# A change to a kernel

A Trainium2 kernel in raw Bass. Each change is traced through the code before it is run; then its result is given, and at the end why.

## The inputs

From the reference program:

~~~python
kernel_name = 'mk_perceiver_d1_seqx_r4_8a0a61'
~~~

The reference program's inputs, by name, type and shape:

~~~text
x: float32 [8, 64, 256]
ctx_1024: float32 [8, 1024, 256]
L0_xattn_Wq: float32 [256, 256]
L0_xattn_Wkv: float32 [32, 256]
L0_xattn_Wc: float32 [256, 256]
L0_attn_wq: float32 [1024, 256]
L0_attn_wk: float32 [1024, 256]
L0_attn_wv: float32 [1024, 256]
L0_attn_wo: float32 [256, 1024]
L0_ffn_rW1: float32 [128, 256]
L0_ffn_rb1: float32 [128]
L0_ffn_ln_g: float32 [128]
L0_ffn_ln_b: float32 [128]
L0_ffn_rW2: float32 [8, 128]
L0_ffn_rb2: float32 [8]
L0_ffn_qW: float32 [8, 256, 256]
L0_ffn_qb: float32 [8, 256]
L0_ffn_kW: float32 [8, 256, 256]
L0_ffn_kb: float32 [8, 256]
L0_ffn_vW: float32 [8, 256, 256]
L0_ffn_vb: float32 [8, 256]
L0_ffn_oW: float32 [8, 256, 256]
L0_ffn_ob: float32 [8, 256]
~~~

## The kernel

This version passes the check below. Parts that the changes do not touch are left out, as marked.

~~~python
from contextlib import ExitStack
import concourse.bass as bass
from concourse import mybir
F32 = mybir.dt.float32
U32 = mybir.dt.uint32
ALU = mybir.AluOpType
ACT = mybir.ActivationFunctionType
AX = mybir.AxisListType
P = 128
EPS = 1e-5
NORM_GROUPS = [(0, 1, 2, 3), (0, 1), (2, 3), (0, 1), (2, 3), (0, 1, 2, 3)]
class Tile:
    def __init__(self, c, i=None, first=0):
        self.c, self.i = c, i
        self.n = first + c if i is None else 8 * i + (first + c)
        self.two = c % 2
        self.t = c % 4
        self.weights = (c // 4) % 2
        self.expert = c // 4 if i is None else 2 * i + c // 4
    def count(self, per_tile, extra=0):
        return self.n * per_tile + extra
def wait(eng, sem, value):
    if isinstance(value, int) and value <= 0:
        return
    eng.wait_ge(sem, value)
# ... lines 26 to 28 left out
def build(nc, A):
    x_d, out_d = A["x"], A["out"]
    NT, D, H = 4, 256, 16
    B, L, M = A["ctxT"].shape[0], 64, A["ctxT"].shape[3]
    NE = A["w_qkv"].shape[0]
    C = D // P
    HP = H // 2
    CORE0 = NT
    LAST = NT * NE
    ctx = ExitStack()
    with ctx:
        def sb(name, shape, dt=F32):
# ... lines 41 to 49 stand in the diff
        pair_mask = const[:, 136:138]
        causal = const[:, 138:202]
        iota = const[:, 202:210]
        minus_half = const[:, 210:214]
        row_base = sb("row_base", [P, NT], U32)
        xres = sb("xres", [P, NT, D])
        xn = sb("xn", [P, NT, D])
        xnT = sb("xnT", [P, C, NT * P])
# ... lines 58 to 62 left out
        q2T = big[:, 0:8 * 512].rearrange("p (h n) -> p h n", h=HP)
        k2blk = big[:, 4096:12288].rearrange("p (h b j k) -> p h b j k", h=HP, b=B, j=2)
        v2 = big[:, 12288:16384].rearrange("p (b h d) -> p b h d", b=B, h=HP)
        w1q = sb("w1q", [P, C, D])
        w1kv = sb("w1kv", [P, C, 32])
        w1kr = sb("w1kr", [P, C, 8, 16])
# ... lines 69 to 72 left out
        rows = sb("rows", [P, NT], U32)
        mem = sb("mem", [P, NT, D])
        memT = sb("memT", [P, 2, C, P])
        w2q = sb("w2q", [P, C, 1024])
        w2k = sb("w2k", [P, C, 1024])
        w2v = sb("w2v", [P, C, 1024])
        w2o = sb("w2o", [P, HP, D])
        O2T = sb("O2T", [P, 2, HP, P])
# ... lines 81 to 86 left out
        hid = sb("hid", [P, NT, P])
# ... lines 88 to 103 left out
        qkT = sb("qkT", [P, 2, 2 * C, P])
# ... lines 105 to 111 left out
        recip = sb("recip", [P, 2, H])
# ... lines 113 to 117 left out
        ld_mem = [sem(f"ld_mem{t}") for t in range(NT)]
# ... lines 119 to 124 left out
        ln_done = sem("ln_done")
        xT_made, xT_copied = sem("xT_made"), sem("xT_copied")
        x_added = sem("x_added")
        q1_made, q1_copied = sem("q1_made"), sem("q1_copied")
        match_made, match_max, match_read = sem("match_made"), sem("match_max"), sem("match_read")
        rows_ready = sem("rows_ready")
        memT_made, memT_copied = sem("memT_made"), sem("memT_copied")
        kv1_made, k1_copied, v1_copied = sem("kv1_made"), sem("k1_copied"), sem("v1_copied")
# ... lines 133 to 137 left out
        sub_done = sem("sub_done")
        exp_done = sem("exp_done")
        sum_done = sem("sum_done")
        recip_done, r_ready = sem("recip_done"), sem("r_ready")
        p_ready = sem("p_ready")
# ... lines 143 to 149 stand in the diff
        o2_made, o2_act, o2_dve = sem("o2_made"), sem("o2_act"), sem("o2_dve")
        y2_made = sem("y2_made")
        h_made, hT_made, hT_copied, l_made = sem("h_made"), sem("hT_made"), sem("hT_copied"), sem("l_made")
        r_chain, r_exp_in, r_exp = sem("r_chain"), sem("r_exp_in"), sem("r_exp")
        h_ready, hid_normed = sem("h_ready"), sem("hid_normed")
        gates_ready, gT_made, gT_copied = sem("gates_ready"), sem("gT_made"), sem("gT_copied")
        y_all = sem("y_all")
        final_ready = sem("final_ready")
        def k_of(T, shared):
# ... lines 159 to 164 stand in the diff
            sp.dma_start(xres[:, :, :], x_d.rearrange("(t p) d -> p t d", p=P)).then_inc(ld["x"], 16)
            sp.dma_start(const[:, :], A["const"]).then_inc(ld["const"], 16)
# ... lines 167 to 172 stand in the diff
                    sp.dma_start(w1c[:, :, :], A["w1c"]).then_inc(ld["w1"], 16)
            for t, (name, dst) in enumerate((("w2q", w2q), ("w2k", w2k), ("w2v", w2v), ("w2o", w2o))):
                sp.wait_ge(ld_mem[t], 16)
                sp.dma_start(dst[:, :, :], A[name]).then_inc(ld[name], 16)
            sp.dma_start(rw1[:, :, :], A["rw1"]).then_inc(ld["router"], 16)
            sp.dma_start(rw2[:, :], A["rw2"]).then_inc(ld["router"], 16)
            for dst, name in ((rb1, "rb1"), (lng, "ln_g"), (lnb, "ln_b"), (rb2, "rb2")):
                sp.dma_start(dst[:, :], A[name].partition_broadcast(P)).then_inc(ld["router"], 16)
            sp.dma_start(ob[:, :], A["ob"]).then_inc(ld["ob"], 16)
            def load_expert(e, par, before):
                wait(sp, qk_made, 4 * before)
                wait(sp, v_made, 4 * before)
                sp.dma_start(wqkv[:, par, :], row_of(A["w_qkv"], e)).then_inc(ld_wqkv[par], 16)
                wait(sp, v_copied, 4 * before)
                sp.dma_start(vb[:, par, :], row_of(A["vb"], e).unsqueeze(0).partition_broadcast(P)).then_inc(ld_vb[par], 16)
# ... lines 188 to 202 left out
        def _(pe):
            mm = nc.tensor.matmul
# ... lines 205 to 215 left out
            def core_transposes(T):
                pe.wait_ge(p_ready, T.count(1, 1))
                for half in range(2):
                    wait(pe, pT_copied, T.count(2, half - 1))
                    for j in range(4):
                        p = 4 * half + j
                        last = nc.tensor.transpose(
                            bank[2 + half][:, j * P:(j + 1) * P],
                            E[:, T.two, 2 * p:2 * p + 2].rearrange("p h k -> p (h k)"), ident)
                    last.then_inc(pT_made, 1)
            def core_heads(T, v_sem, v_count):
                pe.wait_ge(pT_copied, T.count(2, 2))
                pe.wait_ge(v_sem, v_count)
                wait(pe, o_copied, T.count(1))
                for p in range(HP):
                    c, q = p // 4, 32 * (p % 4)
                    for b in range(2):
                        last = mm(bank[4][q:q + 32, c * P + 64 * b:c * P + 64 * b + 64], vblk[:, T.two, b, p, :],
# ... lines 234 to 248 stand in the diff
                    last = mm(bank[4 + m][:, :], w1q[:, c, m * P:(m + 1) * P], xnT[:, c, :],
                              start=(c == 0), stop=(c == C - 1))
                last.then_inc(q1_made, 1)
# ... lines 252 to 291 stand in the diff
                for c in range(C):
# ... lines 293 to 349 stand in the diff
                        for b in range(2):
                            last = mm(bank[half][64 * b:64 * b + 64, j * P:(j + 1) * P],
                                      q2T[:, 4 * half + j, t * P + 64 * b:t * P + 64 * b + 64],
                                      k2blk[:, 4 * half + j, 2 * t + b].rearrange("p j k -> p (j k)"),
                                      start=True, stop=True)
                    last.then_inc(s2_made, 1)
            def transposes2(t):
                pe.wait_ge(s2_p, t + 1)
                for half in range(2):
                    wait(pe, pT2_copied, 2 * t + half - 1)
                    for j in range(4):
                        p = 4 * half + j
                        last = nc.tensor.transpose(bank[2 + half][:, j * P:(j + 1) * P],
                                                   E[:, t % 2, 2 * p:2 * p + 2].rearrange("p h k -> p (h k)"), ident)
# ... lines 364 to 376 stand in the diff
                last.then_inc(o2_made, 1)
            def y2(t):
                pe.wait_ge(o2_act, 2 * t + 2)
                pe.wait_ge(o2_dve, 2 * t + 2)
                if t == 0:
                    pe.wait_ge(ld["w2o"], 16)
                for p in range(HP):
# ... lines 384 to 404 stand in the diff
                    last = mm(bank[4][:, t * P:(t + 1) * P], xnT[:, c, t * P:(t + 1) * P], rw1[:, c, :],
                              start=(c == 0), stop=(c == C - 1))
            last.then_inc(h_made, 1)
            def qk(T):
                if T.t == 0:
                    pe.wait_ge(ld_wqkv[T.weights], 16 * (T.c // 8 + 1) if T.i is None else 16 * T.i + 16 * (T.c // 8 + 1))
                wait(pe, qk_copied, T.n - CORE0)
# ... lines 412 to 417 left out
            def v(T):
                wait(pe, o_copied, T.n - 1)
# ... lines 420 to 441 left out
            def step(k, i=None, bounds=(0, LAST)):
# ... lines 443 to 455 left out
                if there(k - 2):
                    made = Tile(k, i, CORE0).n - CORE0
# ... lines 458 to 485 left out
        def _(act):
            def copy(dst, src):
                return nc.scalar.activation(dst, src, ACT.Copy)
            def act_kblk(T, k_sem, k_count, shared):
                act.wait_ge(k_sem, k_count)
                wait(act, s_made, T.count(2, -2))
                for h in range(8 - ACT_HEADS, 8):
                    last = nc.scalar.activation(kblk[:, T.two, :, :, h, :], k_of(T, shared), ACT.Copy,
                                                scale=head_mask[:, h:h + 1])
                last.then_inc(kblk_act, 1)
            def core_exp(T):
                for c in range(2):
                    act.wait_ge(sub_done, T.count(2, c + 1))
                    part = E[:, T.two, 8 * c:8 * c + 8].rearrange("p h k -> p (h k)")
                    nc.scalar.activation(part, part, ACT.Exp).then_inc(exp_done, 1)
            def core_copy_pT(T):
                wait(act, o_made, T.count(1, -1))
                for half in range(2):
                    act.wait_ge(pT_made, T.count(2, half + 1))
                    copy(PT[:, T.two, 4 * half:4 * half + 4].rearrange("p h q -> p (h q)"),
                         bank[2 + half][:, :]).then_inc(pT_copied, 1)
            def core_copy_o(T):
# ... lines 508 to 556 stand in the diff
                    part = E[:, t % 2, 8 * half:8 * half + 8].rearrange("p h k -> p (h k)")
                    nc.scalar.activation(part, part, ACT.Exp).then_inc(s2_exp, 1)
            def copy_pT2(t):
                wait(act, o2_made, 2 * (t - 1))
                for half in range(2):
# ... lines 562 to 581 stand in the diff
                wait(act, kblk_dve, T.count(1, -1))
                for j in range(2 * C):
                    last = nc.scalar.activation(qkT[:, T.two, j, :], bank[5][:, j * P:(j + 1) * P], ACT.Identity,
                                                bias=wqkv[:, T.weights, 3 * C * D + j:3 * C * D + j + 1])
                last.then_inc(qk_copied, 1)
            def step(k, i=None):
                def there(s):
                    return i is not None or 0 <= s < LAST
# ... lines 590 to 614 left out
        def _(pool):
            nc.gpsimd.memset(vblk[:, :, :, :, :], 0.0).then_inc(vblk_zero, 1)
            def root(group):
                ts = NORM_GROUPS[group]
                sl = slice(ts[0], ts[-1] + 1)
                pool.wait_ge(ln_mom, sum(len(g) for g in NORM_GROUPS[:group + 1]))
                nc.gpsimd.tensor_scalar(rstd[:, sl], moments[:, sl, 1], EPS, None, ALU.add).then_inc(ln_eps, 1)
                pool.wait_ge(ln_eps, group + 1)
                nc.gpsimd.tensor_tensor(rstd[:, sl], rstd[:, sl], minus_half[:, 0:len(ts)], ALU.pow)\
                  .then_inc(ln_rstd, 1)
            def scale(two, r, r_sem, r_count, done):
                pool.wait_ge(r_sem, r_count)
                nc.gpsimd.tensor_tensor(E[:, two], E[:, two], r[:, two, :].unsqueeze(2).to_broadcast([P, H, L]),
                                        ALU.mult).then_inc(done, 1)
            pool.wait_ge(ld["const"], 32)
            root(0)
# ... lines 631 to 646 stand in the diff
            root(3)
            root(4)
            def step(k, i=None):
                def there(s):
                    return i is not None or 0 <= s < LAST
# ... lines 652 to 663 left out
        @block.vector
        def _(dve):
# ... lines 666 to 680 stand in the diff
                dve.wait_ge(k_sem, k_count)
                wait(dve, s_made, T.count(2, -2))
                for h in range(8 - ACT_HEADS):
                    last = ve.tensor_scalar(kblk[:, T.two, :, :, h, :], k_of(T, shared), head_mask[:, h:h + 1], None,
                                            ALU.mult)
                last.then_inc(kblk_dve, 1)
            def core_softmax(T):
                for c in range(2):
                    dve.wait_ge(s_made, T.count(2, c + 1))
                    ve.tensor_reduce(mx[:, T.two, 8 * c:8 * c + 8], bank[c][:, :].rearrange("p (h k) -> p h k", h=8),
                                     AX.X, ALU.max).then_inc(max_done, 1)
                wait(dve, pT_made, T.count(2, -2))
                for c in range(2):
                    dve.wait_ge(max_done, T.count(2, c + 1))
                    ve.tensor_tensor(E[:, T.two, 8 * c:8 * c + 8], bank[c][:, :].rearrange("p (h k) -> p h k", h=8),
                                     bc(mx[:, T.two, 8 * c:8 * c + 8], L), ALU.subtract).then_inc(sub_done, 1)
            def core_sum(T, gated):
                wait(dve, p_ready, T.count(1, -1))
                for c in range(2):
                    dve.wait_ge(exp_done, T.count(2, c + 1))
                    ve.tensor_reduce(ssum[:, T.two, 8 * c:8 * c + 8], E[:, T.two, 8 * c:8 * c + 8], AX.X, ALU.add)\
                      .then_inc(sum_done, 1)
                dve.wait_ge(sum_done, T.count(2, 2))
                ve.reciprocal(recip[:, T.two], ssum[:, T.two]).then_inc(recip_done, 1)
                if gated:
                    dve.wait_ge(recip_done, T.count(1, 1))
                    e = T.expert
# ... lines 708 to 717 stand in the diff
                dve.wait_ge(match_read, t + 1)
                ve.tensor_tensor(rows[:, t:t + 1], top8i[:, t, 0:1], row_base[:, t:t + 1], ALU.add)\
                  .then_inc(rows_ready, 1)
            def copy_v1(t):
                dve.wait_ge(k1_copied, t + 1)
                wait(dve, o_made, t - 1)
                for h2 in range(2):
                    r = slice(64 * h2, 64 * h2 + 64)
# ... lines 726 to 780 stand in the diff
                    ve.tensor_reduce(mx[:, t % 2, hs], E[:, t % 2, hs], AX.X, ALU.max).then_inc(s2_max, 1)
                for half in range(2):
# ... lines 783 to 786 left out
            def sum2(t):
                wait(dve, s2_p, t - 1)
                for half in range(2):
                    hs = slice(8 * half, 8 * half + 8)
                    dve.wait_ge(s2_exp, 2 * t + half + 1)
# ... lines 792 to 817 stand in the diff
                ins.then_inc(r_chain, 1)
                dve.wait_ge(r_chain, links[0])
            dve.wait_ge(h_made, 1)
# ... lines 821 to 827 stand in the diff
              .then_inc(h_ready, 1)
            dve.wait_ge(l_made, 1)
            l_ps = bank[1][:, 0:NT * NE].rearrange("p (t e) -> p t e", t=NT)
            link(ve.tensor_tensor(logit[:, :, :], l_ps, rb2[:, :].unsqueeze(1).to_broadcast([P, NT, NE]), ALU.add))
# ... lines 832 to 886 left out
def kernel(**inputs):
# ... lines 888 to 894 left out
    x, ctx = g["x"], g["ctx_1024"]
# ... lines 896 to 922 left out
        packs.append(np.concatenate(parts, axis=1))
# ... lines 924 to 933 left out
    ], axis=1).astype(np.float32)
# ... lines 935 to 945 left out
~~~

## The check

Each version is built for the chip and then run in the instruction-level simulator with its race detector on. The run must end, and the outputs must be finite and agree with the reference within bounds. A version can fail by a data race, a semaphore race, a deadlock, NaN or inf, wrong values, a read of memory that it has not written, or a refusal by the build. The simulator fills memory that was never written with NaN and refuses most reads of bytes that still belong to an earlier tile.

## Change 1, to the kernel above

~~~diff
--- before.py
+++ after.py
@@ -41,9 +41,11 @@
             return ctx.enter_context(nc.sbuf_tensor(name, shape, dt))
         def sem(name):
             return ctx.enter_context(nc.semaphore(name))
-        bank = [ctx.enter_context(nc.psum_tensor(f"bank{i}", [P, 512], F32)) for i in range(6)]
-        match_banks = ctx.enter_context(nc.psum_tensor("bank67", [P, 1024], F32))
-        bank += [match_banks[:, 0:512], match_banks[:, 512:1024]]
+        pair_of_banks = [ctx.enter_context(nc.psum_tensor(f"banks{2 * i}{2 * i + 1}", [P, 1024], F32)) for i in range(4)]
+        bank = [pair_of_banks[i // 2][:, 512 * (i % 2):512 * (i % 2) + 512] for i in range(8)]
+        MATCH_PAIR = (3, 0, 1, 3)
+        KV_BANK = (5, 4, 5, 5)
+        PROJECTED = 12
         const = sb("const", [P, A["const"].shape[1]])
         ident = const[:, 0:128]
         head_mask = const[:, 128:136]
@@ -143,7 +145,8 @@
         pT_made, pT_copied = sem("pT_made"), sem("pT_copied")
         o_made, o_copied = sem("o_made"), sem("o_copied")
         y_made = sem("y_made")
-        p2_made, p2_act, p2_dve = sem("p2_made"), sem("p2_act"), sem("p2_dve")
+        p2_even, p2_odd = sem("p2_even"), sem("p2_odd")
+        p2_act, p2_dve = sem("p2_act"), sem("p2_dve")
         s2_made, s2_masked, s2_max, s2_sub, s2_exp, s2_sum, s2_recip, s2_p = (
             sem(f"s2_{n}") for n in ("made", "masked", "max", "sub", "exp", "sum", "recip", "p"))
         pT2_made, pT2_copied = sem("pT2_made"), sem("pT2_copied")
@@ -159,6 +162,15 @@
             if shared:
                 return qkT[:, T.two, C, :].rearrange("p (b k) -> p b k", b=2).unsqueeze(1).to_broadcast([P, C, 2, L])
             return qkT[:, T.two, C:2 * C].rearrange("p c (b k) -> p c b k", b=2)
+        def copied(n, source, copy, masked):
+            pair, j = n // PROJECTED, n % PROJECTED
+            if j >= HP:
+                return copy(v2[:, 4 * pair + j - HP].rearrange("p h d -> p (h d)"), source[:, :])
+            copy(q2T[:, j, D * pair:D * pair + D], source[:, 0:D])
+            for h2 in range(2):
+                last = masked(k2blk[:, j, 4 * pair:4 * pair + 4, h2, :], source[:, D:2 * D].rearrange("p (b k) -> p b k", b=4),
+                              pair_mask[:, h2:h2 + 1])
+            return last
         block = ctx.enter_context(nc.Block())
         @block.sync
         def _(sp):
@@ -167,6 +179,8 @@
             sp.dma_start(row_base[:, :], A["row_base"]).then_inc(ld["const"], 16)
             sp.dma_start(w1q[:, :, :], A["w1q"]).then_inc(ld["w1"], 16)
             for b in range(B):
+                if b == 6:
+                    sp.wait_ge(rows_ready, 1)
                 sp.dma_start(ctxT[:, b], A["ctxT"][b]).then_inc(ld_ctx[b], 16)
                 if b == 0:
                     sp.dma_start(w1kv[:, :, :], A["w1kv"]).then_inc(ld["w1"], 16)
@@ -234,15 +248,17 @@
                                   PT[:, T.two, p, 64 * b:64 * b + 64], start=True, stop=True,
                                   tile_position=(0, q))
                 last.then_inc(o_made, 1)
-            def transpose_xn(first):
-                for t in range(NT):
-                    pe.wait_ge(ln_done, first + t + 1)
+            def transpose_xn(norm, pair, into):
+                for t in (2 * pair, 2 * pair + 1):
+                    pe.wait_ge(ln_done, NT * norm + t + 1)
                     for c in range(C):
-                        last = nc.tensor.transpose(bank[t][:, c * P:(c + 1) * P], xn[:, t, c * P:(c + 1) * P], ident)
-                    last.then_inc(xT_made, 1)
+                        j = C * (t % 2) + c
+                        last = nc.tensor.transpose(into[:, j * P:(j + 1) * P], xn[:, t, c * P:(c + 1) * P], ident)
+                last.then_inc(xT_made, 1)
             pe.wait_ge(ld["const"], 32)
-            transpose_xn(0)
-            pe.wait_ge(xT_copied, NT)
+            for pair in range(2):
+                transpose_xn(0, pair, bank[pair])
+            pe.wait_ge(xT_copied, 2)
             pe.wait_ge(ld["w1"], 48)
             for m in range(C):
                 for c in range(C):
@@ -252,40 +268,48 @@
             pe.wait_ge(q1_copied, C)
             pe.wait_ge(w1kr_ready, 1)
             def match(t):
-                wait(pe, match_read, t)
+                if t == NT - 1:
+                    pe.wait_ge(match_read, 1)
                 for b in range(2):
                     pe.wait_ge(ld_ctx[2 * t + b], 16)
                 for half in range(M // 512):
                     for b in range(2):
                         for c in range(C):
-                            last = mm(bank[6 + half][64 * b:64 * b + 64, :],
+                            last = mm(bank[2 * MATCH_PAIR[t] + half][64 * b:64 * b + 64, :],
                                       q1T[:, c, t * P + 64 * b:t * P + 64 * b + 64],
                                       ctxT[:, 2 * t + b, c, half * 512:(half + 1) * 512],
                                       start=(c == 0), stop=(c == C - 1))
                 last.then_inc(match_made, 1)
             def mem_transposes(t):
                 pe.wait_ge(ld_mem[t], 16)
-                wait(pe, k1_copied, t)
-                wait(pe, v1_copied, t)
+                if t >= 2:
+                    wait(pe, k1_copied, t)
+                    wait(pe, v1_copied, t)
                 for c in range(C):
-                    last = nc.tensor.transpose(bank[5][:, c * P:(c + 1) * P], mem[:, t, c * P:(c + 1) * P], ident)
+                    last = nc.tensor.transpose(bank[KV_BANK[t]][:, c * P:(c + 1) * P], mem[:, t, c * P:(c + 1) * P], ident)
                 last.then_inc(memT_made, 1)
             def kv1(t):
                 pe.wait_ge(memT_copied, t + 1)
                 for c in range(C):
-                    mm(bank[5][:, 256:384], w1kr[:, c].rearrange("p h d -> p (h d)"),
+                    mm(bank[KV_BANK[t]][:, 256:384], w1kr[:, c].rearrange("p h d -> p (h d)"),
                        memT[:, t % 2, c, :], start=(c == 0), stop=(c == C - 1))
                 for b in range(2):
                     for h2 in range(2):
                         for c in range(C):
-                            last = mm(bank[5][64 * h2:64 * h2 + 64, 384 + 16 * b:400 + 16 * b],
+                            last = mm(bank[KV_BANK[t]][64 * h2:64 * h2 + 64, 384 + 16 * b:400 + 16 * b],
                                       memT[:, t % 2, c, 64 * b:64 * b + 64], w1kv[:, c, 16:32],
                                       start=(c == 0), stop=(c == C - 1))
                 last.then_inc(kv1_made, 1)
             def scores1(t):
+                if t == 0:
+                    pe.wait_ge(match_read, 2)
                 core_scores(Tile(t), lambda c, b: q1T[:, c, t * P + 64 * b:t * P + 64 * b + 64], None, 0)
+            def transposes1(t):
+                if t == 0:
+                    pe.wait_ge(match_read, 3)
+                core_transposes(Tile(t))
             def heads1(t):
-                core_heads(Tile(t), v1_copied, t + 1)
+                core_heads(Tile(t), v1_copied, max(t + 1, 2))
             def y1(t):
                 pe.wait_ge(o_copied, t + 1)
                 pe.wait_ge(match_read, NT)
@@ -293,57 +317,43 @@
                     last = mm(bank[6 + t // 2][:, D * (t % 2):D * (t % 2) + D], OT[:, t, c, :], w1c[:, c, :],
                               start=(c == 0), stop=(c == C - 1))
                 last.then_inc(y_made, 1)
-            match(0)
-            match(1)
-            mem_transposes(0)
-            kv1(0)
-            match(2)
-            scores1(0)
-            mem_transposes(1)
-            kv1(1)
-            match(3)
-            core_transposes(Tile(0))
-            scores1(1)
-            mem_transposes(2)
-            kv1(2)
-            heads1(0)
-            core_transposes(Tile(1))
-            scores1(2)
-            mem_transposes(3)
-            kv1(3)
-            heads1(1)
-            y1(0)
-            core_transposes(Tile(2))
-            scores1(3)
-            heads1(2)
-            y1(1)
-            core_transposes(Tile(3))
-            y1(2)
-            heads1(3)
-            y1(3)
-            transpose_xn(NT)
-            pe.wait_ge(xT_copied, 2 * NT)
-            outputs = [(w, h) for h in range(HP) for w in (w2q, w2k)] + [(w2v, b) for b in range(B)]
-            for j, (w, k) in enumerate(outputs):
-                if j == 0:
+            def transpose_xn2(pair):
+                if pair == 0:
+                    pe.wait_ge(k1_copied, NT)
+                    pe.wait_ge(v1_copied, NT)
+                else:
+                    pe.wait_ge(p2_act, PROJECTED // 2)
+                transpose_xn(1, pair, bank[5])
+            def project(n):
+                pair, j = n // PROJECTED, n % PROJECTED
+                if n == 1:
                     for name in ("w2q", "w2k", "w2v"):
                         pe.wait_ge(ld[name], 16)
-                if j >= 6:
-                    pe.wait_ge(p2_act if j % 2 == 0 else p2_dve, (j - 6) // 2 + 1)
-                if w is w2v:
+                pe.wait_ge(xT_copied, 2 + pair + 1)
+                if n % 2 == 0:
+                    into, made = bank[5], p2_even
+                    wait(pe, p2_act, n // 2)
+                else:
+                    into, made = bank[6 + pair], p2_odd
+                    wait(pe, p2_dve, n // 2)
+                if j < HP:
+                    for i, w in enumerate((w2q, w2k)):
+                        for c in range(C):
+                            last = mm(into[:, D * i:D * i + D], w[:, c, j * P:(j + 1) * P],
+                                      xnT[:, c, 2 * P * pair:2 * P * pair + 2 * P], start=(c == 0), stop=(c == C - 1))
+                else:
+                    b = 4 * pair + j - HP
                     wide = w2v[:, :, :].rearrange("p c (h j d) -> p c h j d", h=HP, j=2)
                     for h2 in range(2):
                         for c in range(C):
-                            last = mm(bank[j % 6][64 * h2:64 * h2 + 64, :], xnT[:, c, 64 * k:64 * k + 64],
+                            last = mm(into[64 * h2:64 * h2 + 64, :], xnT[:, c, 64 * b:64 * b + 64],
                                       wide[:, c, :, h2, :], start=(c == 0), stop=(c == C - 1))
-                else:
-                    for c in range(C):
-                        last = mm(bank[j % 6][:, :], w[:, c, k * P:(k + 1) * P], xnT[:, c, :],
-                                  start=(c == 0), stop=(c == C - 1))
-                last.then_inc(p2_made, 1)
-            pe.wait_ge(p2_act, 12)
-            pe.wait_ge(p2_dve, 12)
+                last.then_inc(made, 1)
             def scores2(t):
+                pe.wait_ge(p2_act, PROJECTED // 2 * (t // 2 + 1))
+                pe.wait_ge(p2_dve, PROJECTED // 2 * (t // 2 + 1))
+                if t == 0:
+                    pe.wait_ge(sub_done, 2 * NT)
                 for half in range(2):
                     wait(pe, s2_masked, 2 * t + half - 1)
                     for j in range(4):
@@ -364,13 +374,15 @@
                     last.then_inc(pT2_made, 1)
             def heads2(t, half):
                 pe.wait_ge(pT2_copied, 2 * t + half + 1)
+                if t + half == 0:
+                    pe.wait_ge(o_copied, NT)
                 wait(pe, o2_act, 2 * t + half)
                 wait(pe, o2_dve, 2 * t + half)
                 for j in range(4):
                     for b in range(2):
                         for h2 in range(2):
                             r = slice(64 * h2, 64 * h2 + 64)
-                            last = mm(bank[4 + h2][r, j * P + 64 * b:j * P + 64 * b + 64],
+                            last = mm(bank[4][r, j * P + 64 * b:j * P + 64 * b + 64],
                                       v2[r, 2 * t + b, 4 * half + j, :],
                                       PT[r, t % 2, 4 * half + j, 64 * b:64 * b + 64], start=True, stop=True,
                                       tile_position=(64 * h2, 64 * h2))
@@ -384,21 +396,79 @@
                     last = mm(bank[6 + t // 2][:, D * (t % 2):D * (t % 2) + D], O2T[:, t % 2, p, :], w2o[:, p, :],
                               start=(p == 0), stop=(p == HP - 1))
                 last.then_inc(y2_made, 1)
+            match(0)
+            match(1)
+            match(2)
+            mem_transposes(0)
+            kv1(0)
+            match(3)
+            mem_transposes(1)
+            scores1(0)
+            kv1(1)
+            mem_transposes(2)
+            kv1(2)
+            scores1(1)
+            transposes1(0)
+            heads1(0)
+            scores1(2)
+            y1(0)
+            transposes1(1)
+            mem_transposes(3)
+            heads1(1)
+            kv1(3)
+            y1(1)
+            transposes1(2)
+            heads1(2)
+            scores1(3)
+            y1(2)
+            transpose_xn2(0)
+            project(1)
+            project(0)
+            project(3)
+            project(2)
+            project(5)
+            transposes1(3)
+            project(4)
+            heads1(3)
+            project(7)
+            y1(3)
+            for n in (6, 9, 8, 11, 10):
+                project(n)
             scores2(0)
+            transpose_xn2(1)
+            project(13)
+            project(12)
             scores2(1)
+            for n in (15, 14, 17, 16):
+                project(n)
             transposes2(0)
+            project(19)
             heads2(0, 0)
+            project(18)
             heads2(0, 1)
-            for t in range(1, NT):
-                if t + 1 < NT:
-                    scores2(t + 1)
-                transposes2(t)
-                y2(t - 1)
-                heads2(t, 0)
-                heads2(t, 1)
-            y2(NT - 1)
-            transpose_xn(2 * NT)
-            pe.wait_ge(xT_copied, 3 * NT)
+            project(21)
+            project(20)
+            project(23)
+            project(22)
+            transposes2(1)
+            scores2(2)
+            y2(0)
+            heads2(1, 0)
+            scores2(3)
+            heads2(1, 1)
+            transposes2(2)
+            y2(1)
+            heads2(2, 0)
+            heads2(2, 1)
+            transposes2(3)
+            heads2(3, 0)
+            y2(2)
+            heads2(3, 1)
+            transpose_xn(2, 0, bank[5])
+            y2(3)
+            pe.wait_ge(xT_copied, 5)
+            transpose_xn(2, 1, bank[5])
+            pe.wait_ge(xT_copied, 6)
             pe.wait_ge(ld["router"], 96)
             for t in range(NT):
                 for c in range(C):
@@ -508,49 +578,29 @@
                 wait(act, y_made, T.count(1, -3))
                 act.wait_ge(o_made, T.count(1, 1))
                 copy(OT[:, T.t].rearrange("p c q -> p (c q)"), bank[4][:, 0:C * P]).then_inc(o_copied, 1)
-            def copy_xT(first):
-                for t in range(NT):
-                    act.wait_ge(xT_made, first + t + 1)
-                    copy(xnT[:, :, t * P:(t + 1) * P],
-                         bank[t][:, 0:C * P].rearrange("p (c q) -> p c q", c=C)).then_inc(xT_copied, 1)
-            copy_xT(0)
+            def copy_xT(norm, pair, source):
+                act.wait_ge(xT_made, 2 * norm + pair + 1)
+                copy(xnT[:, :, 2 * P * pair:2 * P * pair + 2 * P].rearrange("p c (t q) -> p c t q", t=2),
+                     source[:, :].rearrange("p (t c q) -> p c t q", t=2, c=C)).then_inc(xT_copied, 1)
+            for pair in range(2):
+                copy_xT(0, pair, bank[pair])
             for m in range(C):
                 act.wait_ge(q1_made, m + 1)
                 copy(q1T[:, m, :], bank[4 + m][:, :]).then_inc(q1_copied, 1)
             def copy_memT(t):
                 act.wait_ge(memT_made, t + 1)
-                copy(memT[:, t % 2].rearrange("p c q -> p (c q)"), bank[5][:, 0:C * P]).then_inc(memT_copied, 1)
+                copy(memT[:, t % 2].rearrange("p c q -> p (c q)"), bank[KV_BANK[t]][:, 0:C * P]).then_inc(memT_copied, 1)
             def copy_k1(t):
                 act.wait_ge(kv1_made, t + 1)
                 wait(act, kblk_dve, t - 1)
-                copy(qkT[:, t % 2, C, :], bank[5][:, 256:384]).then_inc(k1_copied, 1)
+                copy(qkT[:, t % 2, C, :], bank[KV_BANK[t]][:, 256:384]).then_inc(k1_copied, 1)
+            def kblk1(t):
                 act_kblk(Tile(t), k1_copied, t + 1, True)
-            copy_memT(0)
-            copy_k1(0)
-            copy_memT(1)
-            copy_k1(1)
-            core_exp(Tile(0))
-            core_copy_pT(Tile(0))
-            copy_memT(2)
-            copy_k1(2)
-            core_exp(Tile(1))
-            core_copy_o(Tile(0))
-            core_copy_pT(Tile(1))
-            copy_memT(3)
-            copy_k1(3)
-            core_exp(Tile(2))
-            core_copy_o(Tile(1))
-            core_copy_pT(Tile(2))
-            core_exp(Tile(3))
-            core_copy_o(Tile(2))
-            core_copy_pT(Tile(3))
-            core_copy_o(Tile(3))
-            copy_xT(NT)
-            for n in range(12):
-                j = 2 * n
-                act.wait_ge(p2_made, j + 1)
-                dst = q2T[:, n, :] if n < HP else v2[:, j - 16].rearrange("p h d -> p (h d)")
-                copy(dst, bank[j % 6][:, :]).then_inc(p2_act, 1)
+            def copy_projected(n):
+                act.wait_ge(p2_even, n // 2 + 1)
+                copied(n, bank[5], copy, masked).then_inc(p2_act, 1)
+            def masked(dst, src, mask):
+                return nc.scalar.activation(dst, src, ACT.Copy, scale=mask)
             def exp2(t):
                 for half in range(2):
                     act.wait_ge(s2_sub, 2 * t + half + 1)
@@ -562,20 +612,65 @@
                     act.wait_ge(pT2_made, 2 * t + half + 1)
                     copy(PT[:, t % 2, 4 * half:4 * half + 4].rearrange("p h q -> p (h q)"),
                          bank[2 + half][:, :]).then_inc(pT2_copied, 1)
-            def copy_o2(t):
+            def copy_o2(t, half):
                 wait(act, y2_made, t - 1)
-                for half in range(2):
-                    act.wait_ge(o2_made, 2 * t + half + 1)
-                    copy(O2T[0:64, t % 2, 4 * half:4 * half + 4].rearrange("p h q -> p (h q)"),
-                         bank[4][0:64, :]).then_inc(o2_act, 1)
+                act.wait_ge(o2_made, 2 * t + half + 1)
+                copy(O2T[0:64, t % 2, 4 * half:4 * half + 4].rearrange("p h q -> p (h q)"),
+                     bank[4][0:64, :]).then_inc(o2_act, 1)
+            copy_memT(0)
+            copy_k1(0)
+            kblk1(0)
+            copy_memT(1)
+            copy_k1(1)
+            kblk1(1)
+            copy_memT(2)
+            copy_k1(2)
+            core_exp(Tile(0))
+            kblk1(2)
+            core_exp(Tile(1))
+            core_copy_pT(Tile(0))
+            core_copy_o(Tile(0))
+            core_exp(Tile(2))
+            core_copy_pT(Tile(1))
+            copy_memT(3)
+            core_copy_o(Tile(1))
+            copy_k1(3)
+            kblk1(3)
+            core_copy_pT(Tile(2))
+            core_copy_o(Tile(2))
+            copy_xT(1, 0, bank[5])
+            core_exp(Tile(3))
+            copy_projected(0)
+            copy_projected(2)
+            core_copy_pT(Tile(3))
+            core_copy_o(Tile(3))
+            for n in (4, 6, 8, 10):
+                copy_projected(n)
+            copy_xT(1, 1, bank[5])
+            copy_projected(12)
             exp2(0)
+            copy_projected(14)
+            copy_projected(16)
             exp2(1)
-            for t in range(NT):
-                copy_pT2(t)
-                copy_o2(t)
-                if t + 2 < NT:
-                    exp2(t + 2)
-            copy_xT(2 * NT)
+            copy_pT2(0)
+            copy_projected(18)
+            copy_o2(0, 0)
+            copy_projected(20)
+            copy_o2(0, 1)
+            copy_projected(22)
+            copy_pT2(1)
+            exp2(2)
+            copy_o2(1, 0)
+            exp2(3)
+            copy_o2(1, 1)
+            copy_pT2(2)
+            copy_o2(2, 0)
+            copy_o2(2, 1)
+            copy_pT2(3)
+            copy_o2(3, 0)
+            copy_o2(3, 1)
+            copy_xT(2, 0, bank[5])
+            copy_xT(2, 1, bank[5])
             def copy_qk(T):
                 act.wait_ge(qk_made, T.n - CORE0 + 1)
                 wait(act, s_made, T.count(2, -2))
@@ -631,16 +726,17 @@
             pool.wait_ge(ld["w1"], 48)
             nc.gpsimd.tensor_copy(w1kr[:, :, :, :], w1kv[:, :, 0:16].unsqueeze(2).to_broadcast([P, C, 8, 16]))\
               .then_inc(w1kr_ready, 1)
-            order = [("g", 0), ("g", 1), ("g", 2), ("s", 0), ("g", 3), ("s", 1), ("s", 2), ("s", 3)]
-            for what, t in order:
-                if what == "g":
-                    pool.wait_ge(rows_ready, t + 1)
-                    pool.indirect_dma_start(
-                        mem[:, t, :], None, A["ctx"],
-                        bass.IndirectOffsetOnAxis(ap=rows[:, t:t + 1], axis=0)).then_inc(ld_mem[t], 16)
-                else:
-                    scale(t % 2, recip, recip_done, t + 1, p_ready)
+            def gather(t):
+                pool.wait_ge(rows_ready, t + 1)
+                pool.indirect_dma_start(
+                    mem[:, t, :], None, A["ctx"],
+                    bass.IndirectOffsetOnAxis(ap=rows[:, t:t + 1], axis=0)).then_inc(ld_mem[t], 16)
+            for t in range(NT):
+                gather(t)
+            for t in range(NT - 1):
+                scale(t % 2, recip, recip_done, t + 1, p_ready)
             root(1)
+            scale((NT - 1) % 2, recip, recip_done, NT, p_ready)
             root(2)
             for t in range(NT):
                 scale(t % 2, recip, s2_recip, t + 1, s2_p)
@@ -666,15 +762,16 @@
             ve = nc.vector
             def bc(ap, n):
                 return ap.unsqueeze(2).to_broadcast([P, ap.shape[1], n])
-            def normalise(group, ts, src, dst, done):
-                before = sum(len(g) for g in NORM_GROUPS[:group])
-                for j, t in enumerate(ts):
+            def norm_moments(group, src):
+                ts, before = NORM_GROUPS[group], sum(len(g) for g in NORM_GROUPS[:group])
+                for t in ts:
                     ve.bn_stats(stats[:, t], src(t)).then_inc(ln_stat, 1)
                 for j, t in enumerate(ts):
                     dve.wait_ge(ln_stat, before + j + 1)
                     ve.bn_aggr(moments[:, t], stats[:, t]).then_inc(ln_mom, 1)
+            def norm_apply(group, src, dst, done):
                 dve.wait_ge(ln_rstd, group + 1)
-                for t in ts:
+                for t in NORM_GROUPS[group]:
                     ve.tensor_scalar(dst(t), src(t), moments[:, t, 0:1], rstd[:, t:t + 1],
                                      ALU.subtract, ALU.mult).then_inc(done, 1)
             def core_kblk(T, k_sem, k_count, shared):
@@ -708,10 +805,11 @@
                     gate = gates[:, T.t, e:e + 1] if isinstance(e, int) else gates[:, T.t, bass.ds(e, 1)]
                     ve.tensor_scalar(rgate[:, T.two], recip[:, T.two], gate, None, ALU.mult).then_inc(r_ready, 1)
             dve.wait_ge(ld["x"], 16)
-            normalise(0, NORM_GROUPS[0], lambda t: xres[:, t], lambda t: xn[:, t], ln_done)
+            norm_moments(0, lambda t: xres[:, t])
+            norm_apply(0, lambda t: xres[:, t], lambda t: xn[:, t], ln_done)
             def search(t):
                 dve.wait_ge(match_made, t + 1)
-                whole = match_banks[:, :]
+                whole = pair_of_banks[MATCH_PAIR[t]][:, :]
                 ve.max(top8[:, t], whole).then_inc(match_max, 1)
                 dve.wait_ge(match_max, t + 1)
                 ve.max_index(top8i[:, t], top8[:, t], whole).then_inc(match_read, 1)
@@ -726,55 +824,34 @@
                     for b in range(2):
                         last = ve.tensor_copy(
                             vblk[r, t % 2, b, :, 16 * h2:16 * h2 + 16],
-                            bank[5][r, 384 + 16 * b:400 + 16 * b].unsqueeze(1).to_broadcast([64, HP, 16]))
+                            bank[KV_BANK[t]][r, 384 + 16 * b:400 + 16 * b].unsqueeze(1).to_broadcast([64, HP, 16]))
                 last.then_inc(v1_copied, 1)
-            def add_y(t, done, count):
-                dve.wait_ge(done, count)
-                ve.tensor_tensor(xres[:, t], bank[6 + t // 2][:, D * (t % 2):D * (t % 2) + D], xres[:, t], ALU.add)\
-                  .then_inc(x_added, 1)
+            def add_y(stage, pair, made):
+                dve.wait_ge(made, 2 * pair + 2)
+                for t in (2 * pair, 2 * pair + 1):
+                    ve.tensor_tensor(xres[:, t], bank[6 + pair][:, D * (t % 2):D * (t % 2) + D], xres[:, t], ALU.add)\
+                      .then_inc(x_added, 1)
+                dve.wait_ge(x_added, NT * stage + 2 * pair + 2)
+                norm_moments(1 + 2 * stage + pair, lambda t: xres[:, t])
+            def norm_y(stage, pair):
+                norm_apply(1 + 2 * stage + pair, lambda t: xres[:, t], lambda t: xn[:, t], ln_done)
             dve.wait_ge(ld["const"], 32)
             dve.wait_ge(vblk_zero, 1)
-            def kv(t):
+            def kblk1(t):
                 core_kblk(Tile(t), k1_copied, t + 1, True)
-                copy_v1(t)
-            search(0)
-            search(1)
-            kv(0)
-            search(2)
-            core_softmax(Tile(0))
-            core_sum(Tile(0), False)
-            kv(1)
-            search(3)
-            core_softmax(Tile(1))
-            core_sum(Tile(1), False)
-            kv(2)
-            core_softmax(Tile(2))
-            core_sum(Tile(2), False)
-            kv(3)
-            core_softmax(Tile(3))
-            core_sum(Tile(3), False)
-            for half in range(2):
-                for t in (2 * half, 2 * half + 1):
-                    add_y(t, y_made, 2 * half + 2)
-                dve.wait_ge(x_added, 2 * half + 2)
-                normalise(1 + half, NORM_GROUPS[1 + half], lambda t: xres[:, t], lambda t: xn[:, t], ln_done)
-            for n in range(12):
-                j = 2 * n + 1
-                dve.wait_ge(p2_made, j + 1)
-                if n < HP:
-                    src = bank[j % 6][:, :].rearrange("p (b k) -> p b k", b=B)
-                    for h2 in range(2):
-                        last = ve.tensor_scalar(k2blk[:, n, :, h2, :], src, pair_mask[:, h2:h2 + 1], None, ALU.mult)
-                else:
-                    last = ve.tensor_copy(v2[:, j - 16].rearrange("p h d -> p (h d)"), bank[j % 6][:, :])
-                last.then_inc(p2_dve, 1)
-            def softmax2(t):
+            def copy_projected(n):
+                dve.wait_ge(p2_odd, n // 2 + 1)
+                copied(n, bank[6 + n // PROJECTED], ve.tensor_copy, masked).then_inc(p2_dve, 1)
+            def masked(dst, src, mask):
+                return ve.tensor_scalar(dst, src, mask, None, ALU.mult)
+            def mask2(t):
                 wait(dve, pT2_made, 2 * (t - 1))
                 for half in range(2):
                     hs = slice(8 * half, 8 * half + 8)
                     dve.wait_ge(s2_made, 2 * t + half + 1)
                     ve.tensor_tensor(E[:, t % 2, hs], bank[half][:, :].rearrange("p (h k) -> p h k", h=8),
                                      causal.unsqueeze(1).to_broadcast([P, 8, L]), ALU.add).then_inc(s2_masked, 1)
+            def softmax2(t):
                 for half in range(2):
                     hs = slice(8 * half, 8 * half + 8)
                     dve.wait_ge(s2_masked, 2 * t + half + 1)
@@ -792,26 +869,71 @@
                     ve.tensor_reduce(ssum[:, t % 2, hs], E[:, t % 2, hs], AX.X, ALU.add).then_inc(s2_sum, 1)
                 dve.wait_ge(s2_sum, 2 * t + 2)
                 ve.reciprocal(recip[:, t % 2], ssum[:, t % 2]).then_inc(s2_recip, 1)
-            def copy_o2(t):
+            def copy_o2(t, half):
                 wait(dve, y2_made, t - 1)
-                for half in range(2):
-                    dve.wait_ge(o2_made, 2 * t + half + 1)
-                    ve.tensor_copy(O2T[64:128, t % 2, 4 * half:4 * half + 4].rearrange("p h q -> p (h q)"),
-                                   bank[5][64:128, :]).then_inc(o2_dve, 1)
+                dve.wait_ge(o2_made, 2 * t + half + 1)
+                ve.tensor_copy(O2T[64:128, t % 2, 4 * half:4 * half + 4].rearrange("p h q -> p (h q)"),
+                               bank[4][64:128, :]).then_inc(o2_dve, 1)
+            search(0)
+            search(1)
+            search(2)
+            kblk1(0)
+            copy_v1(0)
+            search(3)
+            core_softmax(Tile(0))
+            kblk1(1)
+            kblk1(2)
+            core_sum(Tile(0), False)
+            core_softmax(Tile(1))
+            copy_v1(1)
+            core_sum(Tile(1), False)
+            core_softmax(Tile(2))
+            copy_v1(2)
+            core_sum(Tile(2), False)
+            copy_v1(3)
+            add_y(0, 0, y_made)
+            kblk1(3)
+            norm_y(0, 0)
+            core_softmax(Tile(3))
+            copy_projected(1)
+            core_sum(Tile(3), False)
+            copy_projected(3)
+            copy_projected(5)
+            copy_projected(7)
+            add_y(0, 1, y_made)
+            norm_y(0, 1)
+            copy_projected(9)
+            copy_projected(11)
+            mask2(0)
             softmax2(0)
+            copy_projected(13)
+            mask2(1)
             sum2(0)
             softmax2(1)
+            copy_projected(15)
             sum2(1)
-            for t in range(NT):
-                copy_o2(t)
-                if t + 2 < NT:
-                    softmax2(t + 2)
-                    sum2(t + 2)
-            for half in range(2):
-                for t in (2 * half, 2 * half + 1):
-                    add_y(t, y2_made, 2 * half + 2)
-                dve.wait_ge(x_added, NT + 2 * half + 2)
-                normalise(3 + half, NORM_GROUPS[3 + half], lambda t: xres[:, t], lambda t: xn[:, t], ln_done)
+            copy_projected(17)
+            copy_o2(0, 0)
+            copy_projected(19)
+            copy_projected(21)
+            copy_projected(23)
+            copy_o2(0, 1)
+            mask2(2)
+            softmax2(2)
+            mask2(3)
+            copy_o2(1, 0)
+            sum2(2)
+            softmax2(3)
+            copy_o2(1, 1)
+            sum2(3)
+            add_y(1, 0, y2_made)
+            copy_o2(2, 0)
+            copy_o2(2, 1)
+            norm_y(1, 0)
+            copy_o2(3, 0)
+            copy_o2(3, 1)
+            add_y(1, 1, y2_made)
+            norm_y(1, 1)
             links = [0]
             def link(ins):
                 links[0] += 1
@@ -821,7 +943,8 @@
             dve.wait_ge(ld["router"], 96)
             h_ps = bank[4][:, :].rearrange("p (t j) -> p t j", t=NT)
             link(ve.tensor_tensor(hid[:, :, :], h_ps, rb1[:, :].unsqueeze(1).to_broadcast([P, NT, P]), ALU.add))
-            normalise(5, NORM_GROUPS[5], lambda t: hid[:, t], lambda t: hid[:, t], hid_normed)
+            norm_moments(5, lambda t: hid[:, t])
+            norm_apply(5, lambda t: hid[:, t], lambda t: hid[:, t], hid_normed)
             dve.wait_ge(hid_normed, NT)
             link(ve.tensor_tensor(hid[:, :, :], hid[:, :, :], lng[:, :].unsqueeze(1).to_broadcast([P, NT, P]), ALU.mult))
             ve.tensor_tensor(hid[:, :, :], hid[:, :, :], lnb[:, :].unsqueeze(1).to_broadcast([P, NT, P]), ALU.add)\
~~~

### Trace

1. The hunks in order:
 - PSUM becomes four two-bank tensors; `MATCH_PAIR`, `KV_BANK`, `PROJECTED` appear.
 - `p2_made` splits into `p2_even` and `p2_odd`.
 - A helper `copied` writes q2T, k2blk, v2.
 - SP waits `rows_ready` before context block 6.
 - `transpose_xn` works on pairs of tiles; `xT_made` and `xT_copied` now count pairs.
 - `match`, `mem_transposes`, `kv1`, `scores1`, `heads1` change banks and waits.
 - `project` replaces the projection loop; `heads2` uses bank 4 only.
 - The PE, ACT, Pool and DVE program orders are rewritten.
 - Normalisation splits into `norm_moments` and `norm_apply`, and `add_y` works per pair.

2. Space. Before, six [P, 512] fp32 tensors of 2 KiB and one of 4 KiB made 16 KiB per partition. Now four of 4 KiB make 16 KiB. The Trainium skill gives PSUM eight banks of 2 KiB, so this fits exactly. Each matmul output stays in one 512-column half. SBUF gains nothing.

3. First normalisation and xT. `norm_apply(0, ...)` increments `ln_done` four times. PE waits `NT * norm + t + 1`, which is 1 to 4. Pair 0 fills bank 0 with j = 0..3, 512 columns; pair 1 fills bank 1. ACT waits `xT_made` 1 then 2. Source order (t c q) matches the write index j = 2*(t%2)+c, and the destination shape is [128, 2, 2, 128]. PE waits `xT_copied` 2 before q1 in banks 4 and 5. Closed.

4. Match banks. match(0) uses pair 3, match(1) pair 0, match(2) pair 1, match(3) pair 3 again. Banks 0 and 1 were drained by ACT before `pe.wait_ge(xT_copied, 2)`. Reuse of pair 3 is held by `pe.wait_ge(match_read, 1)`, met by search(0)'s `max_index`. scores1(0) writes banks 0 and 1 after `match_read` 2, so search(1) has finished. Closed by those waits.

5. Can SP's new wait stall a context load that search(0) needs? `b == 6` feeds only match(3), which reads blocks 6 and 7. search(0) needs blocks 0 and 1, issued earlier, and then raises `rows_ready` to 1. No cycle.

6. Key/value banks, tiles 0 and 1. Tile 0 uses bank 5, tile 1 bank 4; both were read by the q1 copies, covered by `pe.wait_ge(q1_copied, C)`. For t < 2 there is no k1/v1 wait, and none is needed. copy_v1 waits `k1_copied` t+1, so ACT's k copy and the DVE read in one bank are ordered.

7. Tile 2. PE executes
 `if t >= 2: wait(pe, k1_copied, t); wait(pe, v1_copied, t)`
 so mem_transposes(2) needs `k1_copied` >= 2 and `v1_copied` >= 2. Bank 5 was last used by tile 0, yet the wait asks for tile 1's copy too. Is that copy reachable without tile 2's work?
 - `v1_copied` is raised by one at the end of each `copy_v1`. The second increment comes from `copy_v1(1)`.
 - The DVE order is: search(0), search(1), search(2), kblk1(0), copy_v1(0), search(3), core_softmax(Tile(0)), kblk1(1), kblk1(2), core_sum(Tile(0)), core_softmax(Tile(1)), copy_v1(1).
 - kblk1(2) is `core_kblk(Tile(2), k1_copied, 3, True)`, whose first line is `dve.wait_ge(k_sem, k_count)`: `k1_copied` >= 3.
 - The third `k1_copied` increment is ACT's copy_k1(2), which waits `kv1_made` >= 3.
 - The third `kv1_made` increment is at the end of PE's kv1(2), which in PE order directly follows mem_transposes(2).

8. Simulation of that point.
 - PE: match(0), match(1), match(2), mem_transposes(0), kv1(0) (kv1_made 1), match(3), mem_transposes(1), scores1(0) (s_made 2), kv1(1) (kv1_made 2), then mem_transposes(2).
 - ACT: copy_k1(0) and copy_k1(1) run, leaving `k1_copied` = 2, and kblk1(1) follows. copy_memT(2) waits `memT_made` 3, which mem_transposes(2) would give.
 - DVE: copy_v1(0) leaves `v1_copied` = 1. core_softmax(Tile(0)) has its `s_made` 1 and 2. kblk1(1) has `k1_copied` 2; its s_made wait is 2*1-2 = 0 and is skipped. kblk1(2) then waits `k1_copied` 3 against 2.
 - PE waits `v1_copied` 2 against 1.
 PE waits for DVE, DVE waits for ACT, ACT waits for PE.

9. Could something else release it? `copy_v1` is the only printed function that raises `v1_copied`, and every printed call is in the DVE list. Each engine takes its own wait instructions in program order, so DVE cannot reach copy_v1(1) past kblk1(2). A second cycle stands behind the first: core_softmax(Tile(1)) also precedes copy_v1(1) and waits `s_made` 3, which scores1(1) gives; scores1(1) follows mem_transposes(2) on PE. The stop does not depend on timing.

10. Does anything fail earlier on the way? The gathers run as `rows_ready` rises to 4; search(3) precedes the blocked DVE instruction. Pool then waits in scale(0) for `recip_done` 1, which needs core_sum(Tile(0)), behind kblk1(2). copy_v1(0) waits `vblk_zero`, so its target is initialised. copy_k1(1) writes qkT slot 1, tile 0 slot 0. kv1(1) writes bank 4 only after memT_copied 2, and core_softmax(0) reads banks 0 and 1, which no PE instruction before the stop writes again. memT slots 0 and 1 are distinct for the tiles reached. No unordered access is found in the part that executes.

11. Remaining places, not reached.
 - heads1(0) asks `v1_copied` 2 before reusing bank 4, which protects tile 1's v values there.
 - project writes bank 5 for even n after `wait(pe, p2_act, n // 2)`: n = 0 none, n = 12 six, n = 22 eleven. Odd n go to bank 6 or 7 with `p2_dve` n // 2.
 - project(1) goes into bank 6 after `xT_copied` 3, which needs `ln_done` 6, hence add_y(0, 0) has already read that bank.
 - heads2 puts both partition halves in bank 4, where ACT reads 0:64 and DVE 64:128. The skill says different quadrants of one bank may be accessed at once, so this closes.
 - Operands of `copied` are VectorE and ScalarE PSUM reads with SBUF outputs, which are legal.

12. Weighing. The count at mem_transposes(2) and the DVE order kblk1(2) before copy_v1(1) close a loop over PE, DVE and ACT on every schedule. The steps before it showed no race, and the build shows no illegal operand. The forecast is a hang during the first attention stage, with PE held on `v1_copied`.

Verdict before the run: it deadlocks (chance of passing: 3 in 100).

### Result

The version deadlocked.

~~~text
DeadlockException: Deadlock detected!
simulate(): machine quiescent with 53 timeline(s) still parked — deadlock:
  core 0 I-100: parked on SemWait { wait: SyncWait { sync_type: semaphore, id: 149, ant_name: Some("qk_made"), wait_mode: sem_ge_reg, wait_value: None, wait_reg: Some("SP_tmp_97") }, receive_overhead_ns: 0 }
  core 0 I-2068: parked on SemWait { wait: SyncWait { sync_type: semaphore, id: 144, ant_name: Some("memT_made"), wait_mode: sem_ge_imm, wait_value: Some(3), wait_reg: None }, receive_overhead_ns: 8 }
  core 0 I-258: parked on SemWait { wait: SyncWait { sync_type: semaphore, id: 148, ant_name: Some("v1_copied"), wait_mode: sem_ge_imm, wait_value: Some(2), wait_reg: None }, receive_overhead_ns: 29 }
[cut]
~~~

## Trying a fix

Steps 7 and 8 found it: I-258 is PE's `v1_copied` 2, I-2068 is ACT's `memT_made` 3; the rest is cut. Bank 5's previous users are tiles 0 and 2, so tiles 2 and 3 need counts 1 and 3, for `k1_copied` too.

~~~diff
--- before.py
+++ after.py
@@ -284,6 +284,6 @@
                 pe.wait_ge(ld_mem[t], 16)
                 if t >= 2:
-                    wait(pe, k1_copied, t)
-                    wait(pe, v1_copied, t)
+                    wait(pe, k1_copied, 2 * t - 3)
+                    wait(pe, v1_copied, 2 * t - 3)
                 for c in range(C):
                     last = nc.tensor.transpose(bank[KV_BANK[t]][:, c * P:(c + 1) * P], mem[:, t, c * P:(c + 1) * P], ident)
~~~

`copy_v1(0)` supplies count 1 before `kblk1(2)`, so PE reaches `kv1(2)` and frees ACT and DVE. Both readers of tile 0's bank 5 are still awaited; tile 3 keeps 3. Bank 4 stays guarded by `heads1(0)` waiting for `v1_copied` 2. The printed engine orders after this point show no further cycle. The remaining risk is a race in the projection or second attention stage, partly resting on left-out lines, and seems small. Chance of passing: 90 in 100.

The patched version passed the check.

The run confirms that counts 1 and 3 clear the ring with no other fault in the check; the patched version was not run on a chip. The patch cures the fault and adds no wait. The `k1_copied` half was not tested alone: count 2 was already reachable there. Calling `copy_v1(1)` before `kblk1(2)` would be another place for a fix; it was not run. "Both readers of tile 0's bank 5" miscounts: `copy_memT(0)`, `copy_k1(0)` and `copy_v1(0)` read it; the waits cover all three. Nor is all the rest cut: the printed I-100 is SP's wait for `qk_made`, which is no part of the ring.

## Why change 1 failed

The rule comes from the code: a wait must not need an increment that lies behind it, and a reuse wait must cover the last user of the bank. Before the change every tile used bank 5, so a count of t was the right one, and `kv(t)` ran `copy_v1(t)` directly after tile t's `core_kblk`, so it was reachable. A chip would hang too, since the same in-order waits form the ring; not run.

The trace in hindsight. The forecast was right, and steps 7 and 8 decided it. The message settles the PE and ACT waits; DVE's parked wait is not among the printed lines. Step 9's second cycle passes through the same wait in `mem_transposes(2)`. The patched version asks only 1 for tile 2, which clears both rings.

To carry over. When bank assignments and engine orders are rewritten together, recompute each reuse wait from the tile that last held the bank, and trace the awaited increment through every engine's new order for a ring back to the waiter.
